# A change to a kernel

A Trainium2 kernel in raw Bass. Each change is traced through the code before it is run; then its result is given, and at the end why.

## The inputs

From the reference program:

~~~python
kernel_name = 'mk_perceiver_d1_seqx_r4_5be24a'
~~~

The reference program's inputs, by name, type and shape:

~~~text
x: float32 [4, 256, 256]
ctx_1024: float32 [4, 4096, 256]
L0_xattn_Wq: float32 [256, 256]
L0_xattn_bq: float32 [256]
L0_xattn_Wk: float32 [256, 256]
L0_xattn_bk: float32 [256]
L0_xattn_Wv: float32 [256, 256]
L0_xattn_bv: float32 [256]
L0_xattn_Wo: float32 [256, 256]
L0_xattn_bo: float32 [256]
L0_attn_c_attn_w: float32 [256, 768]
L0_attn_c_attn_b: float32 [768]
L0_attn_c_proj_w: float32 [256, 256]
L0_attn_c_proj_b: float32 [256]
L0_ffn_phi_w: float32 [2048, 256]
L0_ffn_phi_b: float32 [2048]
L0_ffn_expert_w: float32 [64, 256, 256]
L0_ffn_expert_b: float32 [64, 256]
~~~

## The kernel

This version passes the check below. Parts that the changes do not touch are left out, as marked.

~~~python
import math
import struct
from contextlib import ExitStack
from dataclasses import dataclass
import concourse.bass as bass
from concourse import mybir
P = 128
B, S, D = 4, 256, 256
NCTX = 4096
TT = B * S // P
QT = S // P
DH = D // P
# ... lines 13 to 38 left out
def at_least(eng, sem, value):
    if not isinstance(value, int) or value > 0:
        eng.wait_ge(sem, value)
@dataclass
class Carried:
    bank: list
# ... lines 45 to 66 left out
def carried_tensors(nc, st, bank, front, back, first, phib, wide, turned):
    def right(name, shape, dt=F32):
        return st.enter_context(nc.sbuf_tensor(name, shape, dt, side="right"))
# ... lines 70 to 73 left out
    return Carried(bank=bank, wide=wide, sem={n: st.enter_context(nc.semaphore(n)) for n in SIGNALS}, front=front, back=back, first=first, phib=phib,
# ... lines 75 to 82 left out
def heads_of(rows):
    return slice((rows % DH) * HPH, (rows % DH + 1) * HPH)
# ... lines 85 to 91 left out
def store_parts(sp, kept, qk_dram, parts, s):
    rows, _ = qk_stage(s)
    sp.wait_ge(kept.sem["low_g"], s + 1)
    sp.dma_start(qk_dram[rows, s // 4].rearrange("r p t -> p r t"), parts).then_inc(kept.sem[f"parts_out{s % 2}"], 16)
def stack_rows(sp, kept, qk_dram, q_rows, k_rows, s):
    rows, _ = qk_stage(s)
    sp.wait_ge(kept.sem[f"parts_out{s % 2}"], 16 * (s // 2 + 1))
    to = q_rows if rows < DH else k_rows
    first = 0
    for count in range(NPART, 0, -1):
        slots = slice(NPART - count, NPART) if rows < DH else slice(0, count)
        sp.dma_start(to[first * HD:(first + count) * HD, heads_of(rows), :],
                     qk_dram[rows, s // 4, slots].rearrange("r (i h) t -> (r i) h t", i=HD)).then_inc(kept.sem[f"rows_in{s}"], 16)
        first += count
def focus_factor(dve, nc, kept, ident):
    left = LOG_FOCUS
    extra = slice(ROWS, ROWS + NPART)
    for r in range(NPART):
# ... lines 110 to 112 left out
        unit = ident[extra, ROWS + r:ROWS + r + 1]
        if r:
            dve.wait_ge(kept.sem["focus_v"], r)
            nc.vector.scalar_tensor_tensor(out=kept.focus[extra, :], in0=unit, scalar=part, in1=kept.focus[extra, :],
                                           op0=ALU.mult, op1=ALU.add).then_inc(kept.sem["focus_v"], 1)
# ... lines 118 to 123 left out
def key_focus(dve, nc, kept, k_rows, half):
# ... lines 125 to 128 left out
    for h, region in enumerate((slice(0, first), slice(first, second), slice(second, S))):
        keys = k_rows[extra, h, :].rearrange("p (b s) -> p b s", s=S)[:, :, region]
        nc.vector.tensor_scalar(keys, keys, kept.focus[extra, 0:1], None, ALU.add).then_inc(kept.sem["frows_v"], 1)
# ... lines 132 to 148 left out
def cross_attention(nc, x_sb, x_stats, x_mv, ident, kept, x_rows, ctx, ctx_turned, w_qk_rows, b_rows, Wv, Wo, bo,
# ... lines 150 to 152 left out
    SL = phi_b.shape[0]
    PIECE = SL // 2
    PIECE_AT, PIECE_EVERY = NCH + 3, 5
    RING = 3
    with ExitStack() as st:
        def sb(name, shape, dt=F32):
            return st.enter_context(nc.sbuf_tensor(name, shape, dt))
        def sem(name):
            return st.enter_context(nc.semaphore(name))
# ... lines 162 to 202 left out
        bank = kept.bank
        pT, pS, pE, pO = bank[0:2], bank[2:4], bank[4:6], bank[6:8]
# ... lines 205 to 245 left out
        def _(sp):
            chunks = ctx.rearrange("b s d -> (b s) d").rearrange("(n p j) d -> n p (j d)", p=P, j=J)
            def load(m):
                at_least(sp, split_g, m - SLOTS + 1)
                sp.dma_start(ctx_in_sb[:, m % SLOTS, :], chunks[m]).then_inc(ctx_in[m % SLOTS], 16)
            def load_turned(n):
                at_least(sp, ctxTlo_g, n - SLOTS + 1)
# ... lines 253 to 293 left out
        def _(pool):
            nc.gpsimd.memset(ident[:], 0.0).then_inc(ident_ok, 1)
            nc.gpsimd.memset(power[:], -0.5).then_inc(ident_ok, 1)
            pool.wait_ge(ident_ok, 1)
            nc.gpsimd.affine_select(out=ident[:], in_=ident[:], compare_op=ALU.not_equal, fill=1.0, base=0,
# ... lines 299 to 322 left out
            for n in range(NCH, B * NCH):
# ... lines 324 to 327 left out
                if b == 1 and c < B:
# ... lines 329 to 331 left out
                    nc.gpsimd.tensor_tensor(x_sb[:, tiles, :], x_sb[:, tiles, :], bo_all.unsqueeze(1).broadcast_to([P, QT, D]),
                                            ALU.add).then_inc(xbo_g, 1)
# ... lines 334 to 339 left out
            def projection_bias(first, end):
                pool.wait_ge(h_v, TT + end)
                nc.gpsimd.tensor_tensor(x_sb[:, first:end, :], x_sb[:, first:end, :],
                                        kept.b_proj[:].unsqueeze(1).broadcast_to([P, end - first, D]), ALU.add).then_inc(xbo_g, 1)
# ... lines 344 to 362 left out
        def _(pe):
            def queries(b):
                for d in range(DH):
                    at_least(pe, scores_v, QT * NCH * b - (DH - 1 - d))
# ... lines 367 to 370 left out
            def transpose_h(b, to):
                pe.wait_ge(h_v, QT * (b + 1))
                for c in range(DH):
                    for q in range(QT):
                        last = nc.tensor.transpose(to[:, c * S + q * P:c * S + (q + 1) * P], h_nat[:, QT * b + q, c * P:(c + 1) * P], ident[:])
                last.then_inc(h1T_mm, 1)
            def score(b, c):
                n = NCH * b + c
                pe.wait_ge(ctxTlo_g, n + 1)
                for q in range(QT):
                    at_least(pe, scores_v, 2 * n + q - 1)
# ... lines 382 to 388 left out
            def transpose_probs(b, c):
                m = NCH * b + c
                to = probs_banks(c)
                for q in range(QT):
                    pe.wait_ge(exp_a, 2 * m + q + 1)
                    at_least(pe, probsTlo_v, 2 * m + q - 3)
                    for j in range(J):
                        last = nc.tensor.transpose(to[q][:, j * P:(j + 1) * P],
                                                   probs[:, c % 2, q, j * P:(j + 1) * P], ident[:])
                    last.then_inc(probsT_mm, 1)
            def mix(b, c):
# ... lines 400 to 402 left out
                for q in range(QT):
# ... lines 404 to 408 left out
                    for j in range(J):
                        cols = slice(j * P, (j + 1) * P)
                        nc.tensor.matmul(pO[q][:], pT_hi[:, c % 2, q, cols], ctx_both[:, m % RING, j, :, :].rearrange("p k d -> p (k d)"),
                                         start=c == 0 and j == 0, stop=c == NCH - 1 and j == J - 1, skip_group_check=True)
                        last = nc.tensor.matmul(pO[q][:, 0:D], pT_lo[:, c % 2, q, cols], ctx_both[:, m % RING, j, 0, :], start=False,
                                                stop=c == NCH - 1 and j == J - 1, skip_group_check=True)
                last.then_inc(pv_mm, 1)
            def transpose_attended(e, to):
                pe.wait_ge(att_v, QT * (e + 1))
                for c in range(DH):
                    for q in range(QT):
                        last = nc.tensor.transpose(to[:, c * S + q * P:c * S + (q + 1) * P], att[:, q, c * P:(c + 1) * P], ident[:])
                last.then_inc(attT_mm, 1)
            def product(e, to):
                pe.wait_ge(attT_a, e + 1)
                for q in range(QT):
                    rows = slice(e * S + q * P, e * S + (q + 1) * P)
                    for c in range(DH):
                        nc.tensor.matmul(to[:, q * D:(q + 1) * D], h1T[:, c, rows], woT[:, c, :], start=c == 0, stop=False)
# ... lines 428 to 431 left out
            def product_of_norm(e, to):
                for q in range(QT):
                    rows = slice(e * S + q * P, e * S + (q + 1) * P)
                    for c in range(DH):
                        nc.tensor.matmul(to[:, q * D:(q + 1) * D], h1T[:, c, rows], woT[:, c, :], start=q == 0 and c == 0, stop=False,
# ... lines 437 to 444 left out
            def transpose_second(e, to):
                pe.wait_ge(h_v, TT + QT * (e + 1))
                for c in range(DH):
                    for q in range(QT):
                        last = nc.tensor.transpose(to[:, c * S + q * P:c * S + (q + 1) * P],
                                                   h2[:, QT * (e % 2) + q, c * P:(c + 1) * P], ident[:])
                last.then_inc(h2T_mm, 1)
            def project_qk(s):
                rows, tokens_of = qk_stage(s)
                pe.wait_ge(h2T_a, 2)
                pe.wait_ge(wq_a, WQ_A)
                at_least(pe, rest_v, s - 1)
                for c in range(DH):
                    last = nc.tensor.matmul(pS[s % 2][:], kept.w_qkv[:, c, rows * P:(rows + 1) * P], h2T[:, c, tokens_of],
# ... lines 459 to 499 left out
            for c in range(NCH):
# ... lines 501 to 504 left out
                if c == 0:
                    pe.wait_ge(wvo_in, 48)
                    for a in range(DH):
                        for j in range(DH):
                            last = nc.tensor.transpose(pO[1][:, a * D + j * P:a * D + (j + 1) * P],
                                                       w_nat["o"][:, j, a * P:(a + 1) * P], ident[:])
# ... lines 511 to 551 left out
        def _(act):
            def load_phi(k):
                at_least(act, phi_out, 16 * k)
                cols = slice(k % 2 * PIECE, (k % 2 + 1) * PIECE)
                nc.scalar.dma_start(phi_piece[:, 0, :], phi_turned[:, k * PIECE:(k + 1) * PIECE]).then_inc(phi_in, 16)
                nc.scalar.dma_start(phi_piece[:, 1, :], phi_turned[0:1, cols].broadcast_to([P, PIECE])).then_inc(phi_in, 16)
# ... lines 558 to 564 left out
            def first_turned(b, frm):
                act.wait_ge(h1T_mm, b + 1)
                nc.scalar.copy(h1T[:, :, tokens(b)], split_halves(frm[:])).then_inc(h1T_a, 1)
# ... lines 568 to 571 left out
            def ctx_turned_high(n):
                at_least(act, scores_mm, 2 * (n - RING + 1))
                act.wait_ge(ctxT_in[n % SLOTS], arrivals(n))
                nc.scalar.copy(ctxT_hi[:, n % RING, :, :], turned_in[:, n % SLOTS, :, :]).then_inc(ctxThi_a, 1)
            def ctx_high(m):
                at_least(act, pv_mm, m - RING + 1)
                act.wait_ge(ctx_in[m % SLOTS], arrivals(m))
                nc.scalar.copy(ctx_both[:, m % RING, :, 0, :], by_tile(m)).then_inc(ctxhi_a, 1)
# ... lines 580 to 590 left out
            def probs_high(b, c):
                m = NCH * b + c
                for q in range(QT):
                    act.wait_ge(probsT_mm, 2 * m + q + 1)
                    nc.scalar.copy(pT_hi[:, c % 2, q, :], probs_banks(c)[q][:]).then_inc(probsThi_a, 1)
            def attended_turned(e, frm):
                act.wait_ge(attT_mm, e + 1)
                at_least(act, prod_mm, e)
                nc.scalar.copy(attT[:], split_halves(frm[:])).then_inc(attT_a, 1)
            def second_turned(e, frm):
                act.wait_ge(h2T_mm, e + 1)
                nc.scalar.copy(h2T[:, :, tokens(e)], split_halves(frm[:])).then_inc(h2T_a, 1)
            def reorder_weights(a):
                for rows in range(2 * DH):
                    cols = slice(rows * P, (rows + 1) * P)
                    nc.scalar.activation(kept.w_qkv[:, a, cols].rearrange("p (i h) -> p i h", i=HD),
                                         w_by_head[:, a, cols].rearrange("p (h i) -> p i h", i=HD), ACT.Identity,
                                         scale=ATT_SCALE if rows < DH else 1.0).then_inc(wq_a, 1)
            def high_part(s):
                rows, _ = qk_stage(s)
# ... lines 611 to 614 left out
                nc.scalar.activation(parts(s)[:, part_slot(s, 0), :], pS[s % 2][:], ACT.Identity, bias=kept.b_qk[:, rows:rows + 1]).then_inc(high_a, 1)
            def middle_part(s):
                act.wait_ge(rest_v, s + 1)
                nc.scalar.copy(parts(s)[:, part_slot(s, 1), :], rest(s)).then_inc(middle_a, 1)
# ... lines 619 to 646 left out
            nc.scalar.copy(w_qk, pO[0][:].rearrange("p (a d) -> p a d", a=DH)).then_inc(weights_a, 1)
# ... lines 648 to 652 left out
            for c in range(NCH):
# ... lines 654 to 656 left out
                if c == 0:
                    act.wait_ge(weights_mm, WOT_MM)
                    nc.scalar.copy(woT[:], pO[1][:].rearrange("p (a d) -> p a d", a=DH)).then_inc(weights_a, 1)
                if c == 1:
                    act.wait_ge(weights_mm, W2_MM)
                    nc.scalar.copy(w2[:], pO[1][:].rearrange("p (a d) -> p a d", a=DH)).then_inc(weights_a, 1)
# ... lines 663 to 687 left out
        def _(dve):
# ... lines 689 to 691 left out
            def first_statistics(first, end):
# ... lines 693 to 696 left out
                nc.vector.tensor_scalar(ve[:, first:end], mv[:, first:end, 1], LN_EPS, None, ALU.add).then_inc(ve_v, 1)
# ... lines 698 to 704 left out
            def query_bias(b):
                tiles = slice(QT * b, QT * (b + 1))
                at_least(dve, qsum_v, b)
# ... lines 708 to 710 left out
            def add_constant(first, end):
                dve.wait_ge(qsum_v, end // QT)
                nc.vector.tensor_scalar(qbk[:, first:end], qbk[:, first:end], small[:, DH:DH + 1], None, ALU.add).then_inc(qbk_v, 1)
            def queries_low(b):
                for d in range(DH):
                    dve.wait_ge(qkhi_a, DH * b + d + 1)
                    nc.vector.scalar_tensor_tensor(out=qk_lo[:, d, :], in0=pS[d][:, 0:S], scalar=small[:, d:d + 1],
                                                   in1=qk_hi[:, d, :].bitcast(F32), op0=ALU.add, op1=ALU.subtract).then_inc(qklo_v, 1)
            def scores_out(b, c):
                n = NCH * b + c
                for q in range(QT):
                    dve.wait_ge(scores_mm, 2 * n + q + 1)
                    at_least(dve, exp_a, 2 * n + q + 1 - QT * NCH)
                    nc.vector.tensor_scalar(scores[q][:, c * CH:(c + 1) * CH], pS[q][:], qbk[:, b * QT + q:b * QT + q + 1], None,
                                            ALU.add, ALU.max,
# ... lines 726 to 742 left out
            def normalise(b):
                dve.wait_ge(rinv_v, b + 1)
                dve.wait_ge(pv_mm, NCH * (b + 1))
                at_least(dve, attT_mm, b)
                for q in range(QT):
                    nc.vector.tensor_scalar(att[:, q, :], pO[q][:, 0:D], rinv[:, q:q + 1], None, ALU.mult).then_inc(half_v, 1)
                for q in range(QT):
                    dve.wait_ge(half_v, QT * b + q + 1)
                    nc.vector.scalar_tensor_tensor(out=att[:, q, :], in0=pO[q][:, D:2 * D], scalar=rinv[:, q:q + 1], in1=att[:, q, :],
                                                   op0=ALU.mult, op1=ALU.add).then_inc(att_v, 1)
            def add_product(e, frm):
                dve.wait_ge(prod_mm, e + 1)
                dve.wait_ge(xbo_g, B)
                for q in range(QT):
                    t = QT * e + q
                    nc.vector.tensor_tensor(x_sb[:, t, :], frm[:, q * D:(q + 1) * D], x_sb[:, t, :], ALU.add).then_inc(xadd_v, 1)
            def second_statistics(e):
# ... lines 760 to 767 left out
                nc.vector.tensor_scalar(ve2[:, QT * e:QT * (e + 1)], x_mv[:, QT * e:QT * (e + 1), 1], LN_EPS, None, ALU.add).then_inc(ve_v, 1)
            def second_norm(e):
                dve.wait_ge(rstd_g, 2 + e + 1)
                at_least(dve, h2T_mm, e - 1)
# ... lines 772 to 775 left out
            def rest_of(s):
                rows, _ = qk_stage(s)
                dve.wait_ge(high_a, s + 1)
                at_least(dve, low_g, s - 1)
                nc.vector.scalar_tensor_tensor(out=rest(s), in0=pS[s % 2][:], scalar=kept.b_qk[:, rows:rows + 1],
                                               in1=parts(s)[:, part_slot(s, 0), :], op0=ALU.add, op1=ALU.subtract).then_inc(rest_v, 1)
# ... lines 782 to 816 left out
            for c in range(NCH):
# ... lines 818 to 822 left out
                if c == 2:
                    dve.wait_ge(weights_mm, BO_MM)
                    nc.vector.tensor_tensor(bo_all, pO[1][:, 0:D], bo_all, ALU.add).then_inc(small_v, 1)
# ... lines 826 to 845 left out
            for c in range(NCH):
# ... lines 847 to 849 left out
                if c == 0:
                    focus_factor(dve, nc, kept, ident)
# ... lines 852 to 864 left out
def self_attention(nc, x_sb, x_stats, x_mv, x_ve, x_rstd, ident, kept, more, qk_dram, phi_dram):
# ... lines 866 to 869 left out
    with ExitStack() as st:
        def sb(name, shape, dt=F32):
            return st.enter_context(nc.sbuf_tensor(name, shape, dt))
        def sem(name):
            return st.enter_context(nc.semaphore(name))
# ... lines 875 to 889 left out
        bank = kept.bank
        psS, psX, psT, psO = bank[0:3], bank[3], bank[4:7], bank[7]
# ... lines 892 to 930 left out
        def _(pool):
            nc.gpsimd.memset(causal[:], 0.0).then_inc(const_g, 1)
            nc.gpsimd.tensor_copy(ident_bf[:], ident[:]).then_inc(consts_g, 1)
# ... lines 934 to 964 left out
            for i in range(GROUPS):
# ... lines 966 to 972 left out
                if i == 5:
                    pool.wait_ge(h_v, TT + QT * B)
                    nc.gpsimd.tensor_tensor(x_sb[:, QT * LAST:TT, :], x_sb[:, QT * LAST:TT, :],
                                            b_proj[:].unsqueeze(1).broadcast_to([P, QT, D]), ALU.add).then_inc(xb_g, 1)
# ... lines 977 to 988 left out
        def _(pe):
            def project_qk(s):
                rows, tokens = qk_stage(s)
                for c in range(DH):
                    last = nc.tensor.matmul(psX[:], w_qkv[:, c, rows * P:(rows + 1) * P], hT[:, c, tokens],
                                            start=c == 0, stop=c == 1)
                last.then_inc(qk_mm, 1)
            def project_v(s):
                for t in range(2):
                    for c in range(DH):
                        last = nc.tensor.matmul(bank[V_BANK[s]][:, t * D:(t + 1) * D],
# ... lines 1000 to 1002 left out
            def transpose_attended():
                pe.wait_ge(att_v, QT * B)
                for c in range(DH):
                    for q in range(QT):
                        last = nc.tensor.transpose(psT[0][:, c * S + q * P:c * S + (q + 1) * P], kept.att[:, q, c * P:(c + 1) * P], ident[:])
                last.then_inc(attT_mm, 1)
            def product_of_norm():
                for q in range(QT):
                    for c in range(DH):
                        nc.tensor.matmul(psT[2][:, q * D:(q + 1) * D], h1T[:, c, (QT * LAST + q) * P:(QT * LAST + q + 1) * P],
                                         kept.woT[:, c, :], start=q == 0 and c == 0, stop=False, skip_group_check=True)
            def product_of_attended():
                pe.wait_ge(attT_a, B)
                for q in range(QT):
                    for c in range(DH):
                        last = nc.tensor.matmul(psT[2][:, q * D:(q + 1) * D], kept.attT[:, c, q * P:(q + 1) * P], kept.w2[:, c, :],
                                                start=False, stop=c == DH - 1, skip_group_check=True)
                last.then_inc(prod_mm, 1)
            def transpose_second():
                pe.wait_ge(h_v, TT + QT * B)
                for c in range(DH):
                    for q in range(QT):
                        last = nc.tensor.transpose(psX[:, c * S + q * P:c * S + (q + 1) * P],
                                                   kept.h2[:, QT * (LAST % 2) + q, c * P:(c + 1) * P], ident[:])
                last.then_inc(h2T_mm, 1)
            def score(G, part):
                g = G % NG
                to = psS[part]
                at_least(pe, exp_a, 2 * GH * (G - 1) + HEADS_DONE[part] if G else 0)
# ... lines 1032 to 1046 left out
            def transpose(G):
                g = G % NG
                pe.wait_ge(norm_g, 2 * G + 2)
                at_least(pe, pT_a, G)
                at_least(pe, pT_v, 2 * G)
                for h in range(GH):
                    to = psT[h // 2][:, (h % 2) * S:(h % 2 + 1) * S]
                    nc.tensor.transpose(to[:, 0:P], eA[:, g, h, :], ident[:])
                    last = nc.tensor.transpose(to[:, P:S], eB[:, g, h, 0:P], ident[:])
                    if h % 2:
                        last.then_inc(t_mm, 1)
                for h in range(GH):
                    last = nc.tensor.transpose(psT[2][:, h * P:(h + 1) * P], eB[:, g, h, P:S], ident[:])
                last.then_inc(t_mm, 1)
            def mix(G):
                b, g = G // NG, G % NG
                half = g // 2
                if g % 2 == 0:
                    pe.wait_ge(vpad_g, 8 * b + 4 * half + 4)
                    at_least(pe, o_a, DH * b + half)
# ... lines 1067 to 1083 left out
            def transpose_normed(b):
                pe.wait_ge(xh_v, QT * (b + 1))
                for c in range(DH):
                    for q in range(QT):
                        last = nc.tensor.transpose(psS[b][:, c * S + q * P:c * S + (q + 1) * P],
                                                   h_nat[:, QT * b + q, c * P:(c + 1) * P], ident[:])
# ... lines 1090 to 1153 left out
        def _(act):
            def high_part(s):
                rows, _ = qk_stage(s)
                act.wait_ge(qk_mm, s + 1)
                nc.scalar.activation(parts[:, s - 4, part_slot(s, 0), :], psX[:], ACT.Identity, bias=b_qk[:, rows:rows + 1]).then_inc(high_a, 1)
            def middle_part(s):
                act.wait_ge(rest_v, s + 1)
                nc.scalar.copy(parts[:, s - 4, part_slot(s, 1), :], rest[:, s - 4, :]).then_inc(middle_a, 1)
# ... lines 1162 to 1177 left out
            def transposed(G):
                act.wait_ge(t_mm, 3 * G + 1)
                nc.scalar.copy(pT[:, G % 2, 0, :], psT[0][:]).then_inc(pT_a, 1)
            def output(b, half):
                act.wait_ge(av_mm, NG * b + (half + 1) * NG // 2)
                nc.scalar.copy(oT[:, half, b * S:(b + 1) * S], psO[:, half * S:(half + 1) * S]).then_inc(o_a, 1)
            act.wait_ge(attT_mm, B)
            nc.scalar.copy(kept.attT[:], split_halves(psT[0][:])).then_inc(attT_a, 1)
# ... lines 1186 to 1190 left out
            for i in range(GROUPS):
# ... lines 1192 to 1194 left out
                if i + 2 < GROUPS:
                    exps(i + 2, 1)
                    if i == 0:
                        act.wait_ge(h2T_mm, B)
                        nc.scalar.copy(hT[:, :, LAST * S:B * S], split_halves(psX[:])).then_inc(h2T_a, 1)
# ... lines 1200 to 1209 left out
                if i >= GROUPS - 2:
                    b = i - GROUPS + 2
                    act.wait_ge(xhT_mm, b + 1)
                    nc.scalar.copy(hT[:, :, b * S:(b + 1) * S], split_halves(psS[b][:])).then_inc(xhT_a, 1)
            output(LAST, 1)
        @block.vector
        def _(dve):
            def rest_of(s):
                rows, _ = qk_stage(s)
                dve.wait_ge(high_a, s + 1)
                nc.vector.scalar_tensor_tensor(out=rest[:, s - 4, :], in0=psX[:], scalar=b_qk[:, rows:rows + 1],
                                               in1=parts[:, s - 4, part_slot(s, 0), :], op0=ALU.add, op1=ALU.subtract).then_inc(rest_v, 1)
# ... lines 1222 to 1233 left out
            def transposed(G):
                for r in range(1, 3):
                    dve.wait_ge(t_mm, 3 * G + r + 1)
                    nc.vector.tensor_copy(pT[:, G % 2, r, :], psT[r][:]).then_inc(pT_v, 1)
            def values(s):
                dve.wait_ge(v_mm, s + 1)
                nc.vector.tensor_tensor(v_all[:, 2 * s:2 * s + 2, :], bank[V_BANK[s]][:].rearrange("p (t d) -> p t d", t=2),
                                        b_v[:].unsqueeze(1).broadcast_to([P, 2, D]), ALU.add).then_inc(values_v, 1)
            def last_attended():
                for q in range(QT):
                    nc.vector.tensor_scalar(kept.att[:, q, :], bank[6 + q][:, 0:D], kept.rinv[:, q:q + 1], None, ALU.mult).then_inc(half_v, 1)
                for q in range(QT):
                    dve.wait_ge(half_v, q + 1)
                    nc.vector.scalar_tensor_tensor(out=kept.att[:, q, :], in0=bank[6 + q][:, D:2 * D], scalar=kept.rinv[:, q:q + 1],
                                                   in1=kept.att[:, q, :], op0=ALU.mult, op1=ALU.add).then_inc(att_v, 1)
            def last_sums():
                tiles = range(QT * LAST, TT)
                dve.wait_ge(prod_mm, B)
                for q, t in enumerate(tiles):
                    nc.vector.tensor_tensor(x_sb[:, t, :], psT[2][:, q * D:(q + 1) * D], x_sb[:, t, :], ALU.add).then_inc(xadd_v, 1)
# ... lines 1254 to 1260 left out
                nc.vector.tensor_scalar(ve[:], x_mv[:, QT * LAST:TT, 1], LN_EPS, None, ALU.add).then_inc(ve_v, 1)
# ... lines 1262 to 1316 left out
def add_projection(dve, nc, kept, x_sb, b):
    rows = x_sb[:, QT * b:QT * (b + 1), :]
    dve.wait_ge(kept.sem["out_mm"], b + 1)
    nc.vector.tensor_tensor(rows, kept.bank[3][:].rearrange("p (q d) -> p q d", q=QT), rows, ALU.add).then_inc(kept.sem["out_v"], 1)
    dve.wait_ge(kept.sem["out_v"], b + 1)
def output_statistics(dve, nc, x_sb, x_stats, x_mv, x_ve, b, stats_v, mv_v, ve_v, done):
# ... lines 1323 to 1329 left out
    nc.vector.tensor_scalar(x_ve[:, tiles.start:tiles.stop], x_mv[:, tiles.start:tiles.stop, 1], LN_EPS, None, ALU.add).then_inc(ve_v, 1)
def soft_moe(nc, x_sb, x_stats, x_mv, x_ve, x_rstd, ident, kept, disp, highs, y_hi, y_lo, expert_w, expert_b, out):
    NE, HID = expert_w.shape[0], expert_w.shape[2]
    SL = disp[0].shape[1]
    NS = SL // NE
    ST = SL // P
    EPT = P // NS
    LB = SL // 512
    WS = 3
# ... lines 1339 to 1348 left out
    with ExitStack() as st:
        def sb(name, shape, dt=F32):
            return st.enter_context(nc.sbuf_tensor(name, shape, dt))
        def sem(name):
            return st.enter_context(nc.semaphore(name))
        with nc.sbuf_tensor("comb_lo", [P, TT, SL], F32R) as comb_lo:
            pass
        comb = sb("comb", [P, TT, SL])
        with nc.sbuf_tensor("xc_hi", [P, SL], F32R) as xc_hi:
            pass
        xc = sb("xc", [P, 2 * KEPT_PAIRS, D])
        xh = sb("xh", [P, 2, D])
        xhT = sb("xhT", [P, 2, DH, P])
# ... lines 1362 to 1371 left out
        dinv = sb("dinv", [P, LB, EB])
        cneg = sb("cneg", [P, TT, NS])
        csum = sb("csum3", [P, TT, NS])
        cinv = sb("cinv", [P, TT, NS])
        hT = kept.h2T
        h_nat = kept.wide[:].rearrange("p (t d) -> p t d", t=TT)
        phiT = kept.front[:].rearrange("p (c s) -> p c s", c=DH)
        w_more = kept.back[:].rearrange("p (k s) -> p k s", k=WS - 1)
        mixed = phiT[:].rearrange("p a s -> p (a s)").rearrange("p (k d) -> p k d", k=ST)
        w_exp = [a.rearrange("p (n c h) -> p n c h", n=EPT, c=DH)
                 for a in (w_more[:, 0, :], w_more[:, 1, :], hT[:].rearrange("p a t -> p (a t)"))]
        first_hi, wide_hi, front_hi = highs
# ... lines 1384 to 1390 stand in the diff
        def psX(s):
            return bank[(4 + s // 2) % 8][:, (s % 2) * D:(s % 2 + 1) * D]
        w_in, eb_in = [sem(f"w3_in{k}") for k in range(WS)], sem("eb_in")
        rstd_g, h_v, xst_v, xmv_v, xve_v = sem("rstd3_g"), sem("h3_v"), sem("xst3_v"), sem("xmv3_v"), sem("xve3_v")
        x_one_g, dsub_g = kept.sem["x_one_g"], sem("dsub_g")
        pro_mm, pro_v, pro_a = sem("pro3_mm"), sem("pro3_v"), sem("pro3_a")
        L_mm, L_a = sem("L_mm"), sem("L_a")
        dmax_v, dsub_v, dexp_a, dsum_v, dinv_v, dmul_g = (sem(n) for n in ("dmax_v", "dsub_v", "dexp_a", "dsum_v", "dinv_v", "dmul_g"))
        cneg_v, cslot_a, csub_g, cexp_a, csum_v, cinv_v, cmul_g = (sem(n) for n in (
            "cneg_v", "cslot_a", "csub_g", "cexp_a", "csum3_v", "cinv_v", "cmul_g"))
        cT_mm, cT_a, cTlo_v = sem("cT_mm"), sem("cT_a"), sem("cTlo_v")
        yhi_a, ylo_g = sem("yhi_a"), sem("ylo_g")
        xs_mm, clip_v, stat_v, srstd_g, shift_a, tanh_a = (sem(n) for n in (
            "xs_mm", "clip_v", "stat_v", "srstd_g", "shift_a", "tanh_a"))
        xT_mm, xT_a, e_mm, mixed_v = sem("xT_mm"), sem("xT_a"), sem("e_mm"), sem("mixed_v")
        y_mm, y_v, out_done = sem("y_mm"), sem("y_v"), sem("out_done")
        PS_TURN = bank[6:8]
# ... lines 1408 to 1417 left out
            if on_pool(u):
                eng.wait_ge(L_a, u + 1)
            else:
                subtracted(eng, u)
        def by_slot(a):
            return a.rearrange("p (n s) -> p s n", s=NS)
        def unit(u):
            return u // LB, slice(u % LB * 512, (u % LB + 1) * 512)
        def centred(s):
            return xc[:, s, :] if s < 2 * KEPT_PAIRS else disp[0][:, (s - 2 * KEPT_PAIRS) * D:(s - 2 * KEPT_PAIRS + 1) * D]
        def turned_at(s):
# ... lines 1429 to 1434 stand in the diff
        @block.sync
        def _(sp):
            experts = expert_w.rearrange("(k n) (c p) h -> k p n c h", n=EPT, p=P)
            def load(k):
                sp.dma_start(w_exp[k % WS], experts[k]).then_inc(w_in[k % WS], 16)
            for k in range(WS - 1):
                load(k)
            sp.wait_ge(L_mm, LB * TT)
            for j in range(EPT):
                sp.dma_start(mixed[j * NS:(j + 1) * NS, :, :],
                             expert_b.rearrange("(k n) h -> n k h", n=EPT)[j:j + 1].broadcast_to([NS, ST, HID])).then_inc(eb_in, 16)
            load(WS - 1)
            for k in range(WS, ST):
                sp.wait_ge(e_mm, k - WS + 1)
                load(k)
            rows = out.rearrange("b (q p) d -> (b q) p d", p=P)
            for t in range(TT):
                sp.wait_ge(y_v, t + 1)
                sp.dma_start(rows[t], x_sb[:, t, :]).then_inc(out_done, 16)
            sp.wait_ge(out_done, 16 * TT)
        @block.gpsimd
        def _(pool):
# ... lines 1457 to 1460 left out
            def divide_dispatch(u):
                t, cols = unit(u)
                pool.wait_ge(dinv_v, u + 1)
                part = by_expert(disp[t][:, cols])
                nc.gpsimd.tensor_tensor(part, part, dinv[:, u % LB, :].unsqueeze(2).broadcast_to([P, EB, NS]),
                                        ALU.mult).then_inc(dmul_g, 1)
            def subtract_combine(c, first=0, end=LB):
                pool.wait_ge(cneg_v, c + 1)
                for k in range(first, end):
                    part = by_expert(comb[:, c, k * 512:(k + 1) * 512])
                    nc.gpsimd.tensor_tensor(part, part, cneg[:, c, :].unsqueeze(1).broadcast_to([P, EB, NS]),
                                            ALU.add).then_inc(csub_g, 1)
# ... lines 1473 to 1483 left out
            def dispatch_subtract(u):
                t, cols = unit(u)
                pool.wait_ge(dmax_v, u + 1)
                nc.gpsimd.tensor_tensor(by_expert(disp[t][:, cols]), by_expert(comb[:, t, cols]),
# ... lines 1488 to 1510 left out
            def outputs_low(s):
                pool.wait_ge(yhi_a, s + 1)
                nc.gpsimd.tensor_tensor(y_lo[:, s, :], mixed[:, s, :], y_hi[:, s, :].bitcast(F32), ALU.subtract).then_inc(ylo_g, 1)
# ... lines 1514 to 1520 left out
        def _(pe):
            def transpose_h(s):
                pe.wait_ge(h_v, 4)
                for t in range(4):
                    last = nc.tensor.transpose(PS_TURN[s][:, t * P:(t + 1) * P], h_nat[:, 4 + t, s * P:(s + 1) * P], ident[:])
                last.then_inc(pro_mm, 1)
            def logit(u):
                t, cols = unit(u)
                if u >= LB:
                    evicted(pe, u - LB)
                for c in range(DH):
                    last = nc.tensor.matmul(psL[u % 4][:], hT[:, c, t * P:(t + 1) * P], phiT[:, c, cols],
                                            start=c == 0, stop=c == DH - 1)
                last.then_inc(L_mm, 1)
            def early_inputs(t, s):
                pe.wait_ge(dmul_g, LB * t + s // 4 + 1)
                return nc.tensor.matmul(psX(s), disp[t][:, s * P:(s + 1) * P], h_nat[:, t, :],
                                        start=t == 0 and s % 2 == 0, stop=t == TT - 1, skip_group_check=True)
            def slot_inputs(s, first, end):
                for t in range(first, end):
                    pe.wait_ge(dmul_g, LB * t + s // 4 + 1)
                    last = nc.tensor.matmul(psX(s), disp[t][:, s * P:(s + 1) * P], h_nat[:, t, :],
                                            start=t == 0 and s % 2 == 0, stop=t == TT - 1, skip_group_check=True)
                if end == TT:
                    last.then_inc(xs_mm, 1)
# ... lines 1546 to 1554 stand in the diff
                pe.wait_ge(tanh_a, s + 1)
                at_least(pe, xT_a, s - 1)
                for c in range(DH):
                    last = nc.tensor.transpose(psT[s % 2][:, c * P:(c + 1) * P], xh[:, s % 2, c * P:(c + 1) * P], ident[:])
                last.then_inc(xT_mm, 1)
            def experts(s):
                pe.wait_ge(xT_a, s + 1)
                pe.wait_ge(w_in[s % WS], 16 * (s // WS + 1))
                at_least(pe, mixed_v, s - 1)
# ... lines 1564 to 1570 stand in the diff
                for s in range(first, end):
                    pe.wait_ge(ylo_g, s + 1)
                    cols = slice(s * P, (s + 1) * P)
                    nc.tensor.matmul(psY[t], comb_hi[t][:, cols], y_hi[:, s, :], start=s == 0 and (t >= TT // 2 or t % 2 == 0),
                                     stop=False, skip_group_check=True)
                    nc.tensor.matmul(psY[t], comb_hi[t][:, cols], y_lo[:, s, :], start=False, stop=False, skip_group_check=True)
                    last = nc.tensor.matmul(psY[t], comb_lo[:, t, cols], y_hi[:, s, :], start=False, stop=s == ST - 1,
                                            skip_group_check=True)
                return last
            for u in range(NU):
                if u == 3:
                    pe.wait_ge(kept.sem["out_v"], B)
# ... lines 1583 to 1595 left out
            for s in range(EARLY - 2, EARLY):
                early_inputs(TT - 2, s)
            for s in range(EARLY, EARLY + 4):
                evicted(pe, NU - LB + (s - EARLY) // 2)
                slot_inputs(s, 0, TT - 1)
            for s in range(EARLY):
                last = early_inputs(TT - 1, s)
            last.then_inc(xs_mm, EARLY)
            for s in range(EARLY, EARLY + 4):
                slot_inputs(s, TT - 1, TT)
            evicted(pe, NU - 2)
            evicted(pe, NU - 1)
# ... lines 1608 to 1623 stand in the diff
                    slot_inputs(EARLY + 6 + s, 0, TT)
                for t in range(TT // 2):
                    first, end = mixed_until(t, s - 1), mixed_until(t, s)
                    if first == 0 and end > 0:
                        pe.wait_ge(clip_v, 14 if t < 2 else ST)
                        pe.wait_ge(cTlo_v, LB * (t + 1))
                    if end > first:
                        mix(t, first, end)
                    if t == 0 and turn is not None and turn[2] > turn[1] + 2:
                        transpose_combine(turn[0], turn[1] + 2, turn[2])
            experts(ST - 1)
            for t in range(TT // 2):
# ... lines 1636 to 1643 left out
            pe.wait_ge(cTlo_v, LB * (TT // 2 + 1))
# ... lines 1645 to 1648 left out
            for t in range(TT // 2 + 1, TT):
                pe.wait_ge(cTlo_v, LB * (t + 1))
                mix(t, 0, ST).then_inc(y_mm, 1)
        @block.scalar
        def _(act):
            def logits_out(u):
                t, cols = unit(u)
                act.wait_ge(L_mm, u + 1)
                nc.scalar.copy(comb[:, t, cols], psL[u % 4][:]).then_inc(L_a, 1)
            def dispatch_exp(u):
                t, cols = unit(u)
                subtracted(act, u)
                nc.scalar.activation(disp[t][:, cols], disp[t][:, cols], ACT.Exp).then_inc(dexp_a, 1)
            def slot_exp(i):
                c, p = i // NS, i % NS
                act.wait_ge(cneg_v, c + 1)
                column = by_slot(comb[:, c, :])[:, p, :]
                nc.scalar.activation(column, column, ACT.Exp, bias=cneg[:, c, p:p + 1],
                                     accum_out=csum[:, c, p:p + 1]).then_inc(cslot_a, 1)
            def combine_exp(c):
                act.wait_ge(csub_g, LB * (c - SLOTWISE + 1))
                nc.scalar.activation(comb[:, c, :], comb[:, c, :], ACT.Exp).then_inc(cexp_a, 1)
# ... lines 1671 to 1677 stand in the diff
            logits_out(0)
            logits_out(1)
            slot = 0
# ... lines 1681 to 1687 stand in the diff
                    logits_out(v + 2)
                if v >= FIRST_SLOTS:
                    for _ in range(PER_STEP):
                        slot_exp(slot)
                        slot += 1
            def input_tanh(s):
                q = s // 2
                if s % 2 == 0:
                    act.wait_ge(srstd_g, q + 1)
                    nc.scalar.activation(sneg[:, q, :], srstd[:, q, :], ACT.Identity, scale=-1.0).then_inc(shift_a, 1)
                    act.wait_ge(shift_a, 3 * q + 1)
# ... lines 1699 to 1701 left out
                at_least(act, xT_mm, s - 1)
                nc.scalar.activation(xh[:, s % 2, :], centred(s), ACT.Tanh, bias=snmr[:, q, s % 2:s % 2 + 1],
                                     scale=srstd[:, q, s % 2:s % 2 + 1]).then_inc(tanh_a, 1)
            while slot < SLOTWISE * NS:
                slot_exp(slot)
                slot += 1
            combine_exp(SLOTWISE)
            combine_exp(SLOTWISE + 1)
            input_tanh(0)
            for s in range(ST):
                if s + 1 < ST:
# ... lines 1713 to 1719 stand in the diff
                    act.wait_ge(xs_mm, ST)
                if s >= 2:
                    outputs_high(s - 2)
                if s in (8, 10):
                    combine_exp(SLOTWISE + s // 2 - 2)
            outputs_high(ST - 2)
            outputs_high(ST - 1)
            combine_out(TT - 2, 0, LB)
            act.wait_ge(ylo_g, ST)
            combine_out(TT - 1, 0, LB)
        @block.vector
        def _(dve):
# ... lines 1732 to 1735 left out
            nc.vector.tensor_scalar(rest_rows[:], ident[:, 0:1], -1.0, 1.0, ALU.mult, ALU.add).then_inc(pro_v, 1)
# ... lines 1737 to 1739 left out
            def dispatch_max(u):
                t, cols = unit(u)
# ... lines 1742 to 1744 left out
                nc.vector.reduce_max(dmax[:, u % LB, :], by_expert(comb[:, t, cols]), axis=AX.X).then_inc(dmax_v, 1)
            def dispatch_subtract(u):
                t, cols = unit(u)
                dve.wait_ge(dmax_v, u + 1)
                nc.vector.tensor_tensor(by_expert(disp[t][:, cols]), by_expert(psL[u % 4][:]),
                                        dmax[:, u % LB, :].unsqueeze(2).broadcast_to([P, EB, NS]), ALU.subtract).then_inc(dsub_v, 1)
            def dispatch_sum(u):
                t, cols = unit(u)
                dve.wait_ge(dexp_a, u + 1)
                at_least(dve, dinv_v, u - LB + 1)
                nc.vector.reduce_sum(dsum[:, u % LB, :], by_expert(disp[t][:, cols]), axis=AX.X).then_inc(dsum_v, 1)
            def dispatch_invert(u):
                dve.wait_ge(dsum_v, u + 1)
                at_least(dve, dmul_g, u - LB + 1)
# ... lines 1759 to 1762 left out
            def combine_invert(c):
                if c < SLOTWISE:
                    dve.wait_ge(cslot_a, NS * (c + 1))
                else:
                    dve.wait_ge(cexp_a, c - SLOTWISE + 1)
                    nc.vector.reduce_sum(csum[:, c, :], by_slot(comb[:, c, :]), axis=AX.X).then_inc(csum_v, 1)
                    dve.wait_ge(csum_v, c - SLOTWISE + 1)
                nc.vector.reciprocal(cinv[:, c, :], csum[:, c, :]).then_inc(cinv_v, 1)
            dispatch_max(0)
            for v in range(NU + 1):
                if v < NU and not on_pool(v):
# ... lines 1774 to 1783 stand in the diff
                                            ALU.mult, ALU.add).then_inc(pro_v, 1)
                if v:
                    dispatch_sum(v - 1)
                    dispatch_invert(v - 1)
                if v in (4, 11, 18, 25, 28, 31):
                    combine_max((v - 4) // 7 if v < 28 else v // 3 - 5)
                if v in (16, 24):
                    combine_invert(v // 8 - 2)
            def input_statistics(q):
                dve.wait_ge(xs_mm, 2 * q + 2)
                for s in (2 * q, 2 * q + 1):
                    nc.vector.tensor_scalar(centred(s), psX(s), LOW, HIGH, ALU.max, ALU.min).then_inc(clip_v, 1)
                for s in (2 * q, 2 * q + 1):
                    dve.wait_ge(clip_v, s + 1)
                    at_least(dve, stat_v, 5 * q)
                    nc.vector.bn_stats(sstats[:, s % 2, :], centred(s)).then_inc(stat_v, 1)
                for s in (2 * q, 2 * q + 1):
                    dve.wait_ge(stat_v, 5 * q + 1 + s % 2)
                    nc.vector.bn_aggr(smv[:, q, s % 2, :], sstats[:, s % 2, :]).then_inc(stat_v, 1)
                dve.wait_ge(stat_v, 5 * q + 4)
# ... lines 1804 to 1815 stand in the diff
            combine_invert(2)
            for q in range(5):
                input_statistics(q)
            combine_invert(3)
            input_statistics(5)
            dve.wait_ge(eb_in, 16 * EPT)
            for s in range(ST):
                turn = turned_at(s)
                if turn is not None:
                    combine_low(turn[0], turn[1], turn[1] + 2)
                if s:
# ... lines 1827 to 1836 left out
            for t in range(TT):
                dve.wait_ge(y_mm, t + 1)
                nc.vector.tensor_tensor(x_sb[:, t, :], psY[t][:, 0:HID], x_sb[:, t, :], ALU.add).then_inc(y_v, 1)
def perceiver_block(nc, x_rows, ctx, ctx_turned, w_qk_rows, b_rows, Wv, Wo, bo, c_attn_w, c_attn_b, c_proj_w, c_proj_b,
                    phi_turned, phi_b, expert_w, expert_b, out):
    SL = phi_b.shape[0]
    with ExitStack() as st:
        x_sb = st.enter_context(nc.sbuf_tensor("x_sb", [P, TT, D], F32))
# ... lines 1845 to 1848 left out
        ident = st.enter_context(nc.sbuf_tensor("ident", [P, P], F32))
        with nc.sbuf_tensor("front_hi", [P, DH, SL], F32R, side="right") as front_hi:
# ... lines 1851 to 1854 left out
        with nc.sbuf_tensor("wide_hi", [P, SL], F32R, side="right") as wide_hi:
# ... lines 1856 to 1858 left out
        with nc.sbuf_tensor("first_hi", [P, 4, SL], F32R) as first_hi, nc.sbuf_tensor("y_hi", [P, SL // P, D], F32R) as y_hi, \
                nc.sbuf_tensor("y_lo", [P, SL // P, D], F32R) as y_lo:
            pass
        first = st.enter_context(nc.sbuf_tensor("first", [P, 2 * SL], F32))
        bank = [st.enter_context(nc.psum_tensor(f"ps{i}", [P, 512], F32)) for i in range(8)]
        qk_dram = nc.dram_tensor("qk_parts_dram", (2 * DH, 2, NPART, P, HALF), BF16).ap()
        phi_dram = nc.dram_tensor("phi_less_dram", (P, DH * SL), F32).ap()
        with ExitStack() as until_moe:
            kept = carried_tensors(nc, until_moe, bank, front, back, first, phib, wide, turned)
            cross_attention(nc, x_sb, x_stats, x_mv, ident, kept, x_rows, ctx, ctx_turned, w_qk_rows, b_rows, Wv, Wo, bo,
                            c_attn_w, c_attn_b, c_proj_w, c_proj_b, phi_turned, phi_b, qk_dram, phi_dram)
            more = st.enter_context(nc.sbuf_tensor("more", [P, TT - 2, SL], F32))
            self_attention(nc, x_sb, x_stats, x_mv, x_ve, x_rstd, ident, kept, more, qk_dram, phi_dram)
        disp = [first[:, t * SL:(t + 1) * SL] for t in range(2)] + [more[:, t, :] for t in range(TT - 2)]
        soft_moe(nc, x_sb, x_stats, x_mv, x_ve, x_rstd, ident, kept, disp, (first_hi, wide_hi, front_hi), y_hi, y_lo, expert_w, expert_b, out)
# ... lines 1874 to 1894 left out
~~~

## The check

Each version is built for the chip and then run in the instruction-level simulator with its race detector on. The run must end, and the outputs must be finite and agree with the reference within bounds. A version can fail by a data race, a semaphore race, a deadlock, NaN or inf, wrong values, a read of memory that it has not written, or a refusal by the build. The simulator fills memory that was never written with NaN and refuses most reads of bytes that still belong to an earlier tile.

## Change 1, to the kernel above

~~~diff
--- before.py
+++ after.py
@@ -1384,7 +1384,8 @@
         comb_hi = [first_hi[:, 1, :], first_hi[:, 2, :], first_hi[:, 3, :], wide_hi[:], xc_hi[:], front_hi[:, 0, :], first_hi[:, 0, :],
                    front_hi[:, 1, :]]
         bank = kept.bank
-        psL, psT, psE, psC = bank[0:4], bank[4:6], bank[6:8], bank[0:2]
+        psL, psC = bank[0:4], (*bank[0:2], *bank[6:8])
+        psT, psE = ([b[:, k * D:(k + 1) * D] for k in range(2)] for b in bank[4:6])
         psY = [bank[2 + t // 2][:, t % 2 * HID:(t % 2 + 1) * HID] for t in range(TT // 2)] + [
             bank[t][:, 0:HID] for t in range(TT // 2, TT)]
         Y_FROM = (6, 7, 8, 9)
@@ -1429,6 +1430,8 @@
             if 4 <= s < 8:
                 return s - 4, 0, LB
             return (s // 2 - 2, s % 2 * 2, s % 2 * 2 + 2) if 12 <= s else None
+        def turn_ring(c):
+            return LB if c < TT - 2 else 2
         def mixed_until(t, s):
             return max(0, min(4 * (s - Y_FROM[t] + 1), s - 2))
         block = st.enter_context(nc.Block())
@@ -1546,9 +1549,9 @@
             def transpose_combine(c, first, end):
                 for k in range(first, end):
                     pe.wait_ge(cmul_g, LB * c + k + 1)
-                    at_least(pe, cTlo_v, LB * c + k - 1)
+                    at_least(pe, cTlo_v, LB * c + k + 1 - turn_ring(c))
                     for j in range(4):
-                        last = nc.tensor.transpose(psC[k % 2][:, j * P:(j + 1) * P],
+                        last = nc.tensor.transpose(psC[k % turn_ring(c)][:, j * P:(j + 1) * P],
                                                    comb[:, c, (4 * k + j) * P:(4 * k + j + 1) * P], ident[:])
                     last.then_inc(cT_mm, 1)
             def transpose_inputs(s):
@@ -1564,7 +1567,7 @@
                 for n in range(EPT):
                     rows = slice(n * NS, (n + 1) * NS)
                     for c in range(DH):
-                        last = nc.tensor.matmul(psE[s % 2][rows, 0:HID], xhT[:, s % 2, c, rows], w_exp[s % WS][:, n, c, :],
+                        last = nc.tensor.matmul(psE[s % 2][rows, :], xhT[:, s % 2, c, rows], w_exp[s % WS][:, n, c, :],
                                                 start=c == 0, stop=c == 1)
                 last.then_inc(e_mm, 1)
             def mix(t, first, end):
@@ -1608,16 +1611,16 @@
             slot_inputs(EARLY + 4, 0, TT)
             slot_inputs(EARLY + 5, 0, TT)
             for s in range(ST):
-                if s < 2:
-                    pe.wait_ge(clip_v, 2 * s + 2)
+                if s == 0:
+                    pe.wait_ge(clip_v, 2)
                 transpose_inputs(s)
                 turn = turned_at(s)
                 if s == 4:
                     pe.wait_ge(clip_v, EARLY + 4)
                 if turn is not None:
                     transpose_combine(turn[0], turn[1], turn[1] + 2)
-                if 1 <= s <= 2:
-                    pe.wait_ge(clip_v, 2 * s + 4)
+                if s == 1:
+                    pe.wait_ge(clip_v, 4)
                 if s:
                     experts(s - 1)
                 if s < 2:
@@ -1671,7 +1674,7 @@
             def combine_out(c, first, end):
                 for k in range(first, end):
                     act.wait_ge(cT_mm, LB * c + k + 1)
-                    nc.scalar.copy(comb_hi[c][:, k * 512:(k + 1) * 512], psC[k % 2][:]).then_inc(cT_a, 1)
+                    nc.scalar.copy(comb_hi[c][:, k * 512:(k + 1) * 512], psC[k % turn_ring(c)][:]).then_inc(cT_a, 1)
             def outputs_high(s):
                 act.wait_ge(mixed_v, s + 1)
                 nc.scalar.copy(y_hi[:, s, :], mixed[:, s, :]).then_inc(yhi_a, 1)
@@ -1681,7 +1684,7 @@
             for v in range(NU + 1):
                 if v:
                     dispatch_exp(v - 1)
-                if v == LB + 1:
+                if v == LB:
                     act.wait_ge(pro_mm, 2)
                     nc.scalar.copy(hT[:, 1, HALF:2 * HALF], PS_TURN[1][:]).then_inc(pro_a, 1)
                 if v + 2 < NU:
@@ -1713,7 +1716,7 @@
                     input_tanh(s + 1)
                 act.wait_ge(xT_mm, s + 1)
                 at_least(act, e_mm, s - 1)
-                nc.scalar.copy(xhT[:, s % 2, :, :].rearrange("p c s -> p (c s)"), psT[s % 2][:, 0:DH * P]).then_inc(xT_a, 1)
+                nc.scalar.copy(xhT[:, s % 2, :, :].rearrange("p c s -> p (c s)"), psT[s % 2]).then_inc(xT_a, 1)
                 if turned_at(s) is not None:
                     combine_out(*turned_at(s))
                 if s == 2:
@@ -1774,10 +1777,10 @@
                     dispatch_subtract(v)
                 if v + 1 < NU:
                     dispatch_max(v + 1)
-                if v == 2:
+                if v == 1:
                     dve.wait_ge(rstd_g, 2)
                     norm(TT - QT, TT)
-                if v == LB + 1:
+                if v == LB:
                     dve.wait_ge(pro_mm, 1)
                     dve.wait_ge(pro_v, 1)
                     nc.vector.tensor_scalar(hT[:, 0, HALF:2 * HALF], PS_TURN[0][:], rest_rows[:], ident[:, 0:1],
@@ -1804,12 +1807,12 @@
                 nc.vector.tensor_scalar(sve[:, q, :], smv[:, q, :, 1], LN_EPS, None, ALU.add).then_inc(stat_v, 1)
             def outputs(s):
                 dve.wait_ge(e_mm, s + 1)
-                nc.vector.tensor_tensor(mixed[:, s, :], psE[s % 2][:, 0:HID], mixed[:, s, :], ALU.add).then_inc(mixed_v, 1)
+                nc.vector.tensor_tensor(mixed[:, s, :], psE[s % 2], mixed[:, s, :], ALU.add).then_inc(mixed_v, 1)
             def combine_low(c, first, end):
                 for k in range(first, end):
                     cols = slice(k * 512, (k + 1) * 512)
                     dve.wait_ge(cT_a, LB * c + k + 1)
-                    nc.vector.tensor_tensor(comb_lo[:, c, cols], psC[k % 2][:], comb_hi[c][:, cols].bitcast(F32),
+                    nc.vector.tensor_tensor(comb_lo[:, c, cols], psC[k % turn_ring(c)][:], comb_hi[c][:, cols].bitcast(F32),
                                             ALU.subtract).then_inc(cTlo_v, 1)
             combine_max(TT - 2)
             combine_max(TT - 1)
~~~

### Trace

1. The hunks, in order.
- Banks: `psC` becomes banks 0, 1, 6, 7. `psT[0]`, `psT[1]` become the column halves 0:256 and 256:512 of bank 4. `psE[0]`, `psE[1]` become the halves of bank 5. Before, `psT` was banks 4, 5 and `psE` banks 6, 7.
- `turn_ring(c)`: LB for c < 6, else 2.
- `transpose_combine`: target `psC[k % turn_ring(c)]`; the `cTlo_v` wait is loosened by the ring.
- `experts`: output `psE[s % 2][rows, :]`.
- PE loop: `clip_v` waits reduce to 2 at s = 0 and 4 at s = 1.
- `combine_out`: source follows the ring.
- ACT copy of `PS_TURN[1]`: v = LB+1 moves to LB.
- `xhT` copy reads `psT[s % 2]`.
- DVE: `norm` at v = 1; the `PS_TURN[0]` read at v = LB.
- `outputs` and `combine_low` read the new views.

2. Constants. TT = 4·256/128 = 8, D = 256, DH = 2. `psL[u % 4]` with `evicted(pe, u - LB)` and `(4 * k + j)` give LB = 4, SL = 2048, ST = 16, NU = 32. `psY` halves of width HID and `x_sb[:, t, :] + psY[t][:, 0:HID]` give HID = 256, so the 256-column views match `mixed[:, s, :]` and the `xhT` copy. `slot_inputs(EARLY + 6 + s)` for s = 0, 1 ends at slot 15, so EARLY = 8. `psX(s)` is bank (4 + s//2) % 8: slots 0-1 bank 4, 2-3 bank 5, 4-5 bank 6, 6-7 bank 7, 8-15 banks 0-3.

3. Are banks 4 and 5 free of `psX` before reuse? The first write to bank 4 is `transpose_inputs(0)`, after `clip_v >= 2`; clips 0 and 1 are then complete. The first write to bank 5 is `experts(0)` at s = 1, after `clip_v >= 4`, covering slots 2 and 3. Both old users are retired by these two lines.

4. Do two engines meet in bank 4? The Trainium skill, page "PSUM — Partial Sum Buffer", states that two different engines on one bank and quadrant at the same time collide, even on disjoint columns, and that the guard must be by bank, not by address.
- PE `transpose_inputs(s)` waits `tanh_a >= s + 1` and `at_least(pe, xT_a, s - 1)`, then writes half s % 2 of bank 4 over all 128 partitions.
- ACT, trip s: `input_tanh(s + 1)` first, then `wait_ge(xT_mm, s + 1)`, then the copy of `psT[s % 2]`, incrementing `xT_a`.
- s = 0: ACT runs `input_tanh(1)`, `tanh_a` = 2. PE finishes transpose 0, `xT_mm` = 1. ACT starts the copy of bank 4, columns 0:256.
- PE after transpose 0 at s = 0: `turn` is None, no `experts`, then `slot_inputs(14, 0, TT)`; `mixed_until` is 0 so no mix. Then s = 1: `transpose_inputs(1)` waits `tanh_a >= 2`, already met, and `at_least(pe, xT_a, 0)`, which emits nothing because the value is 0. It writes bank 4, columns 256:512.
- The waits in `slot_inputs(14, ...)` are on `dmul_g`, raised by Pool for work that ACT did before its loop; they say nothing of the `xhT` copy.
- So the ACT read of bank 4 (copy 0) and the PE write of bank 4 (transpose 1) have no semaphore between them. Before the change transpose 1 went to bank 5, which is why `s - 1` sufficed.

5. Middle and last trips of the same pair. At s = 2, transpose 2 follows `experts(0)` (waits `xT_a >= 1`), and itself waits `xT_a >= 1`; but `experts(1)`, which waits `xT_a >= 2`, comes after transpose 2 in trip 2. Copy 1 (half 1) is therefore unordered with transpose 2 (half 0). `tanh_a >= 3` does not help: `input_tanh(2)` is issued on ACT before copy 1. The same holds up to s = 15: transpose 15 waits `xT_a >= 14`, while copy 14 is the fifteenth increment. The bytes are disjoint, the bank is the same on every trip.

6. Do two engines meet in bank 5? `experts(s)` waits `at_least(pe, mixed_v, s - 1)`. `experts(1)` at trip 2 emits no `mixed_v` wait and writes columns 256:512, while DVE `outputs(0)` reads columns 0:256 after `e_mm >= 1`. Of its other waits, `xT_a >= 2` comes from copy 1, whose `at_least(act, e_mm, 0)` is empty and which carries nothing from DVE, and `w_in[1] >= 16` comes from SP's weight load. Mixes that wait `ylo_g` begin only at trip 6 and lag by two or more slots. This is a second unordered same-bank pair, met one trip later.

7. Written-bits in bank 5. Each n group has `start=c == 0`, and its two matmuls are adjacent on PE. A start clears the bits of the bank for its quadrants, not the data, per the same page; half 0 is already complete and is only read afterwards. Values in `psE` stay right.

8. The ring of four. For c < 6 the wait is `cTlo_v >= 4c + k - 3`, the reader of the use four turns back, which had the same k and the same bank. c = 0: no waits for k = 0..3; c = 1, k = 0 waits 1; c = 5, k = 3 waits 20. First writes to banks 6, 7 come at s = 4: `clip_v >= EARLY + 4` = 12 covers slots 4-7 and 8-11, so the removed wait of 8 at s = 2 is replaced by that line. For c = 6, k = 0 the wait is 23, above the 21 needed for bank 0; k = 1 waits 24, above 22; k = 2 waits 25, the reader of (6, 0). `cTlo_v` follows `cT_a`, so ACT's read is covered too.

9. Banks 6, 7 against `psY[6]`, `psY[7]`: `mix(t, 0, ST)` waits `cTlo_v >= LB * (t + 1)` = 28 and 32, past the last ring use at c = 5 (count 24). Bank 4 and 5 against `psY[4]`, `psY[5]`: part of those lines is left out.

10. Moved prologue steps. ACT at v = 4 waits `pro_mm >= 2`, DVE at v = 4 waits `pro_mm >= 1`; both keep their waits, so the reads stay ordered. A cycle would depend on where `transpose_h` stands in the PE loop; those lines are left out. `norm` moves one trip earlier behind the same `rstd_g >= 2`; its body is left out.

11. Weighing. Steps 4 and 5 show an ACT read and a PE write of bank 4 with no ordering on every trip from s = 0, and step 6 shows the same for DVE and PE on bank 5. These are absent orderings independent of schedule, though the columns are disjoint, so a detector that tracks only bytes would let the version through with correct values. A deadlock from step 10 is possible but not shown by the printed lines. The forecast is a PSUM bank conflict, first between copy 0 of `psT[0]` and `transpose_inputs(1)`.

Verdict before the run: it fails with a data race (chance of passing: 14 in 100).

### Result

The version failed with a data race.

~~~text
PsumBankConflict: PSUM bank conflict (core 0): Activation READ(ps4) and the earlier PE WRITE(ps4) both use PSUM bank 4, partitions 0-31, and nothing orders them: the earlier instruction is PE instruction #2018 and engine Activation is only synchronized with PE instructions through #2008.
Prior Instruction I-5255 :  PE Matmult out=[dt.float32@ps4_set+384:[[512, 128], [1, 128]]] in=[dt.float32@ident_set:[[128, 128], [1, 128]], dt.float32@xh_set+384:[[512, 128], [1, 128]]] start_tensor_calc=True stop_tensor_calc=True is_transpose=True tile_size=(128, 128) tile_position=(0, 0)  update:S[xT_mm]++1
Current Instruction I-6618 : ACT TensorCopy wait:S[xT_mm]>=1 out=[dt.float32@xhT_set:[[512, 128], [1, 256]]] in=[dt.float32@ps4_set:[[512, 128], [1, 256]]]  update:S[xT_a]++1
Prior Instruction Traceback:
  File
~~~

## Trying a fix

Step 4 found it. PE #2018, out `ps4_set+384`, in `xh_set+384`, is `transpose_inputs(1)` at c = 1; the ACT read of `ps4_set`, waiting `xT_mm>=1`, is copy 0. Activation is synchronized through #2008. Step 6 gives bank 5's twin, mended too. The traceback is cut.

~~~diff
--- before.py
+++ after.py
@@ -1557,5 +1557,5 @@
             def transpose_inputs(s):
                 pe.wait_ge(tanh_a, s + 1)
-                at_least(pe, xT_a, s - 1)
+                at_least(pe, xT_a, s)
                 for c in range(DH):
                     last = nc.tensor.transpose(psT[s % 2][:, c * P:(c + 1) * P], xh[:, s % 2, c * P:(c + 1) * P], ident[:])
@@ -1564,5 +1564,5 @@
                 pe.wait_ge(xT_a, s + 1)
                 pe.wait_ge(w_in[s % WS], 16 * (s // WS + 1))
-                at_least(pe, mixed_v, s - 1)
+                at_least(pe, mixed_v, s)
                 for n in range(EPT):
                     rows = slice(n * NS, (n + 1) * NS)
~~~

Transpose s now follows copy s - 1, and `experts(s)` follows `outputs(s - 1)`, so neither shared bank has a reader beside PE's write. Copy s - 1 needs only `e_mm` and tanh counts raised earlier; `outputs(s - 1)` needs `experts(s - 1)`, one PE trip back. The tighter waits could close a cycle through DVE's left-out lines 1827 to 1836, and the first fault may hide another. Both seem unlikely, so a pass is expected. Chance of passing: 87 in 100.

The patched version passed the check.

The pass confirms that the two waits together cure the fault and that no deadlock shows, though the version was not run on a chip; the `mixed_v` edit was not tested alone. The overlap of each write with the previous slot's read is given up. For bank 4, moving `transpose_inputs(s)` below `experts(s - 1)` would likely also do. The forecast's "needs only `e_mm` and tanh counts" is false: copy s - 1 also waits `xT_mm`, and earlier ACT work waits `cT_mm` and `mixed_v`. Its deadlock risk rested on left-out lines.

## Why change 1 failed

The deciding rule is in the Trainium skill, page "PSUM — Partial Sum Buffer": two engines on one bank and quadrant collide even on disjoint columns. On a chip an overlap raises the collision error and can give the reader wrong data.

Before the change, neighbouring slots of `psT` and of `psE` lay in different banks, so a wait that lagged by two slots was enough.

The trace in hindsight. Step 4 decided it and named the very pair; step 5 carried it through the later trips. Step 11's doubt about a detector that "tracks only bytes" is settled, since the check is by bank and quadrant. The second pair, in step 6, was not reported by a run; the patched version orders it too, so whether the check would have stopped on it alone is not shown. Step 6's "carries nothing from DVE" is too broad: before copy 1, ACT's `input_tanh(2)` reads a slot that DVE clipped, so earlier DVE work does reach copy 1, but `outputs(0)` does not, and the conclusion stands. Part of step 9, and step 10, rested on left-out lines. The patched version keeps the moved prologue steps and passes, so the deadlock that step 11 held possible does not occur.

To carry over. When two slots of a PSUM double buffer are packed into halves of one bank, recheck the writer's wait on the reader: a lag of two slots no longer suffices by itself. Where both touch the same quadrant, the PE write must be ordered against the other engine's read of the immediately preceding slot, here by waiting for it.
